# A change to a kernel

A Trainium2 kernel in raw Bass for eight cores. Each change is traced through the code before it is run; then its result is given, and at the end why.

## The inputs

From the reference program:

~~~python
kernel_name = 'mk_adaln_d1_jaxref_1024_45a2c3'
~~~

The reference program's inputs, by name, type and shape, before any split over the cores:

~~~text
L0_attn_X: float32 [8, 2048, 1024]
L0_attn_Wq: float32 [1024, 1024]
L0_attn_Wk: float32 [1024, 1024]
L0_attn_Wv: float32 [1024, 1024]
L0_attn_W_G: float32 [1024, 1024]
L0_attn_W_O: float32 [1024, 1024]
L0_ffn_W1: float32 [1024, 4096]
L0_ffn_b1: float32 [4096]
L0_ffn_quantum_phases: float32 [4096]
L0_ffn_quantum_weights_real: float32 [4096]
L0_ffn_quantum_weights_imag: float32 [4096]
L0_ffn_W2: float32 [4096, 1024]
L0_ffn_b2: float32 [1024]
L0_c: float32 [8, 1024]
L0_wmod: float32 [1024, 6144]
~~~

## The kernel

This version passes the check below. Parts that the changes do not touch are left out, as marked.

~~~python
import numpy as np
import ml_dtypes
from contextlib import ExitStack
import concourse.bass as bass
import concourse.mybir as mybir
from concourse.bass_utils import run_bass_kernel_spmd
F32 = mybir.dt.float32
BF16 = mybir.dt.bfloat16
AF = mybir.ActivationFunctionType
ALU = mybir.AluOpType
AX = mybir.AxisListType
S, D, H, DH = 2048, 1024, 8, 128
# ... lines 13 to 20 left out
def host_constants():
    cst = {}
    cst["id_bf"] = np.eye(128, dtype=np.float32).astype(ml_dtypes.bfloat16)
# ... lines 24 to 37 left out
N_X = len(STREAM)
STREAM += [("x2", i) for i in range(16)]
ITEM = {key: i for i, key in enumerate(STREAM)}
MODSEG = {"sa": 0, "ca": 1, "ga": 2, "sb": 3, "cb": 4, "gb": 5}
COLUMN = {key: i for i, key in enumerate([(nm, k) for nm in ("ga", "sb", "cb", "gb") for k in range(8)])}
def stream_table():
    slot, nth, behind = [], [], {}
    count, last = [0] * 8, [None] * 8
    for i in range(len(STREAM)):
        s = i % 8 if i < N_EARLY else (i - N_EARLY) % 4 if i < N_X + 8 else (i - N_X) % 2
        slot.append(s)
        nth.append(count[s])
        if last[s] is not None:
            behind[i] = last[s]
        count[s] += 1
        last[s] = i
    return slot, nth, behind
def row_slot_table():
    place = {}
    for k in range(8):
        place[("ga", k)] = k
        place[("wo", k)] = k if k < 4 else k + 4
    for nm in ("sb", "cb"):
        for k in range(8):
            place[(nm, k)] = (0, 1, 8, 9)[k % 4]
    for k in range(8):
        place[("gb", k)] = (2, 3, 0, 1, 0, 1, 8, 9)[k]
    table, count = {}, [0] * 12
    for key, slot in place.items():
        table[key] = (slot, count[slot])
        count[slot] += 1
    return table
WO_DVE, WO_POOL = (4, 5, 0, 2, 6), (1, 3, 7)
# ... lines 71 to 77 stand in the diff
    order = [("hT", 0, dk) for dk in range(8)] + [("vg", 0, j) for j in range(16)]
# ... lines 79 to 100 stand in the diff
    wide = order.index(("wo", 3, 7)) + 1
    for t in range(NT):
        if t > 0:
            order += [("w1", t, fk) for fk in range(32)]
        if t == 0:
            order += [("w2", 0, m) for m in range(8)]
        else:
            for m in range(8):
                order.append(("w2", t, m))
    table, count = {}, [0] * 8
    for i, key in enumerate(order):
        b = i % 8 if i < first else (i - first) % 3 if i < wide else (i - wide + 3) % 8
        table[key] = (b, count[b])
        count[b] += 1
    return table, order
def build_program():
    nc = bass.Bass("TRN2", target_bir_lowering=False)
    X_h = nc.dram_tensor("L0_attn_X", [S, D], F32, kind="ExternalInput").ap()
    Wq_h = nc.dram_tensor("Wq_by_head", [D, D], F32, kind="ExternalInput").ap()
    Wk_h = nc.dram_tensor("Wk_by_head", [D, D], F32, kind="ExternalInput").ap()
    Wv_h = nc.dram_tensor("L0_attn_Wv", [D, D], F32, kind="ExternalInput").ap()
    Wg_h = nc.dram_tensor("L0_attn_W_G", [D, D], F32, kind="ExternalInput").ap()
    Wo_h = nc.dram_tensor("L0_attn_W_O", [D, D], F32, kind="ExternalInput").ap()
    W1_h = nc.dram_tensor("L0_ffn_W1", [D, DFF], F32, kind="ExternalInput").ap()
    W2_h = nc.dram_tensor("L0_ffn_W2", [DFF, D], F32, kind="ExternalInput").ap()
    vec_h = nc.dram_tensor("vecs", [128, 128], F32, kind="ExternalInput").ap()
    b2_h = nc.dram_tensor("L0_ffn_b2", [1, D], F32, kind="ExternalInput").ap()
    c_h = nc.dram_tensor("c_row", [1, D], F32, kind="ExternalInput").ap()
    wmT_h = nc.dram_tensor("wmod_T", [6 * D, D], F32, kind="ExternalInput").ap()
    cst_h = {}
    for name, arr in host_constants().items():
        dt = BF16 if arr.dtype == ml_dtypes.bfloat16 else F32
        cst_h[name] = nc.dram_tensor(name, list(arr.shape), dt, kind="ExternalInput").ap()
# ... lines 134 to 143 left out
    wo = at("wo", 65536, [128, 8, 1024], BF16)
    v_sb = at("v_sb", 81920, [128, 4, 1024], BF16)
    g_sb = at("g_sb", 90112, [128, 4, 1024], BF16)
    gT = [at(f"gT{i}", 98304 + 8192 * i, [128, 8, 512], BF16) for i in range(2)]
# ... lines 148 to 152 left out
    A = 131072
# ... lines 154 to 163 left out
    gated = [at(f"gated{i}", A + 27648 + 1024 * i, [128, 4, 128], BF16) for i in range(3)]
# ... lines 165 to 186 left out
    C = 208896
    id_bf = at("id_bf_sb", C, [128, 128], BF16)
# ... lines 189 to 220 left out
    banks, order = bank_table()
    with ExitStack() as ctx:
        def sem(name):
            return ctx.enter_context(nc.semaphore(name))
        psum = [ctx.enter_context(nc.psum_tensor(f"pb{i}", [128, 512], F32)) for i in range(8)]
# ... lines 226 to 255 left out
        s_v = sem("s_dve_chain")
        s_full = [sem(f"s_bank{i}_full") for i in range(8)]
        s_free = [sem(f"s_bank{i}_copied") for i in range(8)]
        s_qarg = sem("s_quantum_args")
        s_qsin = sem("s_quantum_sines")
        s_silu = sem("s_silu_done")
        s_lnv = sem("s_ln_var_ready")
        s_lns = sem("s_ln_std_ready")
        s_qdone = sem("s_quantum_done")
        s_bcol = sem("s_second_mod_columns")
        s_wg = [sem(f"s_wg{k}_loaded") for k in range(8)]
        s_wqk = [sem(f"s_wqk_head{h}_loaded") for h in range(8)]
        s_w1 = [sem(f"s_w1q{q}_loaded") for q in range(4)]
        s_w2 = [sem(f"s_w2q{q}_loaded") for q in range(4)]
        s_sc = sem("s_scores_mm")
        s_ktp = sem("s_kT_mm")
        s_mask = sem("s_scores_masked")
        s_ktm = sem("s_kT_copied")
        s_kv = sem("s_kv_mm")
        s_m3 = sem("s_m123_ready")
        s_m4 = sem("s_m4_ready")
        s_mb = sem("s_mb_cast")
        s_mp = sem("s_mp_cast")
        s_av = sem("s_av_mm")
        s_gsq = sem("s_gn_squares")
        s_gstd = sem("s_gn_std")
        s_gated = sem("s_gated_ready")
        s_xl = [sem(f"s_xres{i}_loaded") for i in range(3)]
        s_st = [sem(f"s_xres{i}_stored") for i in range(3)]
        s_l2v = sem("s_ln2_var_ready")
        s_l2s = sem("s_ln2_std_ready")
        s_sin = sem("s_sin_ready")
# ... lines 288 to 293 stand in the diff
            eng.wait_ge(s_full[b], u + 1)
        def wait_copied(eng, key):
            b, u = banks[key]
            eng.wait_ge(s_free[b], u + 1)
        def bank(key):
            return psum[banks[key][0]]
        def sem_full(key):
            return s_full[banks[key][0]]
        def sem_copied(key):
            return s_free[banks[key][0]]
        with nc.Block("blk") as blk:
            @blk.sync
            def _(sync):
                def issue(key):
                    kind, k = key
                    i = ITEM[key]
                    dst = slots[slot_of[i]]
                    if kind in MODSEG:
                        src = wmT_h[MODSEG[kind] * 1024 + k * 128:MODSEG[kind] * 1024 + (k + 1) * 128, :]
                    elif kind == "x":
                        src = X_h[k * 128:(k + 1) * 128, :]
                    else:
                        for e in (2 * k, 2 * k + 1):
                            sync.wait_ge(s_st[e % 3], 16 * (e // 3 + 1))
                        src = x2_h[k * 128:(k + 1) * 128, :]
                    if i in behind:
                        sync.wait_ge(s_cons, behind[i] + 1)
                    sync.dma_start(dst[:, :], src).then_inc(s_ld[slot_of[i]], 16)
                def res_load(n):
                    e = n % 32
                    rows, cs = slice((e // 2) * 128, (e // 2 + 1) * 128), slice((e % 2) * 512, (e % 2 + 1) * 512)
                    if n >= 32:
                        sync.wait_ge(s_st[e % 3], 16 * (e // 3 + 1))
                        src = x2_h[rows, cs]
                    else:
                        src = X_h[rows, cs]
                    sync.dma_start(xres[n % 3][:, :], src).then_inc(s_xl[n % 3], 16)
                def res_store(n):
                    e = n % 32
                    rows, cs = slice((e // 2) * 128, (e // 2 + 1) * 128), slice((e % 2) * 512, (e % 2 + 1) * 512)
                    if n < 32:
                        wait_copied(sync, ("wo", e // 8, e % 8))
                        dst = x2_h[rows, cs]
                    else:
                        sync.wait_ge(s_outr, e + 1)
                        dst = out_h[rows, cs]
                    sync.dma_start(dst, xres[n % 3][:, :]).then_inc(s_st[n % 3], 16)
                    if 3 <= n + 2 < 64:
                        sync.wait_ge(s_st[(n - 1) % 3], 16 * ((n - 1) // 3 + 1))
                        res_load(n + 2)
                def transposed(tt):
                    for c in range(4):
                        last = ("x", 4 * tt + c) if tt < 4 else ("x2", 4 * (tt - 4) + c)
# ... lines 347 to 352 stand in the diff
                    first_x(c)
                for key in STREAM[:N_EARLY]:
                    issue(key)
                for k in range(8):
                    if k == 4:
                        sync.wait_ge(s_x0n, 4)
                    sync.dma_start(wvf[k][:, :], Wv_h[k * 128:(k + 1) * 128, :]).then_inc(s_wvf[k], 16)
                for c in range(4):
                    issue(("x", 4 + c))
# ... lines 362 to 369 stand in the diff
                transposed(2)
# ... lines 371 to 389 stand in the diff
                            issue(("x2", 4 * t + 4 + c))
                    for m in range(8):
                        if t < 3 and m == 0:
                            wait_full(sync, ("w1", t, 31))
                            transposed(5 + t)
                        res_store(32 + 8 * t + m)
                for i in range(3):
                    sync.wait_ge(s_st[i], 16 * len(range(i, 64, 3)))
            @blk.gpsimd
            def _(gpsimd):
                def head_weights(h):
                    for dst, src in ((wq, Wq_h), (wk, Wk_h)):
                        gpsimd.dma_start(dst[:, h, :, :], src[h * 128:(h + 1) * 128, :]
                                         ).then_inc(s_wqk[h], 16)
                def centre_right(k):
                    gpsimd.wait_ge(s_vm, k + 1)
                    gpsimd.tensor_tensor(wv[:, k, 512:1024].rearrange("p (h d) -> p h d", h=4),
                                         wvf[k][:, 512:1024].rearrange("p (h d) -> p h d", h=4),
                                         vmean[:, k, 4:8].unsqueeze(2).to_broadcast([128, 4, 128]),
                                         ALU.add).then_inc(s_wvp, 1)
                def row_load(nm, k):
                    slot, _ = row_of[(nm, k)]
                    if nm in MODSEG:
                        src = wmT_h[MODSEG[nm] * 1024 + k * 128:MODSEG[nm] * 1024 + (k + 1) * 128, :]
                    else:
                        src = Wo_h[k * 128:(k + 1) * 128, :]
                    gpsimd.dma_start(rows[slot][:, :], src).then_inc(s_lr[slot], 16)
                def summed(nm, k):
                    gpsimd.wait_ge(s_col, COLUMN[(nm, k)] + 1)
                def wo_scale_pool(k):
                    slot, nth = row_of[("wo", k)]
                    gpsimd.wait_ge(s_lr[slot], 16 * (nth + 1))
                    gpsimd.tensor_tensor(wo[:, k, :], rows[slot][:, :], ga[:, :], ALU.mult).then_inc(s_wop, 1)
# ... lines 423 to 453 left out
                for k in (4, 5):
                    row_load("wo", k)
                wait_full(gpsimd, ("k", 7))
                for k in (6, 7):
                    row_load("wo", k)
                for k in range(4):
                    summed("ga", k)
                    row_load("wo", k)
# ... lines 462 to 482 left out
                wait_full(gpsimd, ("wo", 1, 7))
# ... lines 484 to 511 left out
                gpsimd.wait_ge(s_gated, 32)
                w2_quarter(0)
                wait_full(gpsimd, ("wo", 3, 7))
# ... lines 515 to 517 left out
            def _(tensor):
                pos = [0]
                def take(key):
                    assert order[pos[0]] == key, (order[pos[0]], key)
                    pos[0] += 1
                    b, u = banks[key]
                    if u > 0:
                        tensor.wait_ge(s_free[b], u)
                    return psum[b]
                def transposes_h(tt, dk):
                    p = take(("hT", tt, dk))
                    if dk == 0:
                        tensor.wait_ge(s_cons, ITEM[("x", 4 * tt + 3)] + 1)
                    for c in range(4):
                        mm = tensor.matmul(p[:, c * 128:(c + 1) * 128], hpre[:, c, dk * 128:(dk + 1) * 128],
                                           id_bf[:, :], start=True, stop=True)
                    mm.then_inc(sem_full(("hT", tt, dk)), 1)
                def first_transposes():
                    p = [take(("hT", 0, dk)) for dk in range(8)]
                    for c in range(4):
                        tensor.wait_ge(s_x0n, c + 1)
                        for dk in range(8):
                            mm = tensor.matmul(p[dk][:, c * 128:(c + 1) * 128],
                                               hpre[:, c, dk * 128:(dk + 1) * 128],
                                               id_bf[:, :], start=True, stop=True)
                            if c == 3:
                                mm.then_inc(sem_full(("hT", 0, dk)), 1)
                def first_vg(w):
                    js = range(8) if w == "g" else range(8, 16)
                    p = {}
                    for dk in range(8):
# ... lines 549 to 558 left out
                        for j in js:
                            _, half, c = vg_kind(0, j)
                            if dk == 0:
                                p[j] = take(("vg", 0, j))
                            mm = tensor.matmul(p[j][:, :], hT0[:, dk, c * 128:(c + 1) * 128],
                                               wt[:, dk, half * 512:(half + 1) * 512],
                                               start=(dk == 0), stop=(dk == 7))
                            if dk == 7:
                                mm.then_inc(sem_full(("vg", 0, j)), 1)
# ... lines 568 to 575 left out
                def vg(t, j):
                    w, half, c = vg_kind(t, j)
                    p = take(("vg", t, j))
                    wt = wv if w == "v" else wg
                    for dk in range(8):
# ... lines 581 to 585 left out
                        mm = tensor.matmul(p[:, :], hT_of(t)[:, dk, c * 128:(c + 1) * 128],
                                           wt[:, dk, half * 512:(half + 1) * 512],
                                           start=(dk == 0), stop=(dk == 7))
                    mm.then_inc(sem_full(("vg", t, j)), 1)
                def proj(name, wt, n):
                    t, h = n // 8, n % 8
                    p = take((name, n))
                    if t == 0:
                        tensor.wait_ge(s_wqk[h], 32)
                    for dk in range(8):
                        mm = tensor.matmul(p[:, :], wt[:, h, dk, :], hT_of(t)[:, dk, :],
                                           start=(dk == 0), stop=(dk == 7))
                    mm.then_inc(sem_full((name, n)), 1)
                def skt(n):
# ... lines 600 to 609 left out
                    for c in range(4):
                        mm = tensor.matmul(psum[3][:, c * 128:(c + 1) * 128], k[:, c, :], q[:, c, :],
                                           start=True, stop=True)
                    mm.then_inc(s_sc, 1)
                    if n > 0:
                        tensor.wait_ge(s_ktm, n)
                    for c in range(4):
                        mm = tensor.matmul(psum[4][:, c * 128:(c + 1) * 128], k[:, c, :], id_bf[:, :],
                                           start=True, stop=True)
                    mm.then_inc(s_ktp, 1)
                def kv(n):
                    h = n % 8
                    tensor.wait_ge(s_ktm, n + 1)
                    if n == 0:
                        for j in range(8, 16):
                            wait_copied(tensor, ("vg", 0, j))
                    if n > 0:
                        if n <= 24:
                            tensor.wait_ge(s_m4, n)
                        else:
                            tensor.wait_ge(s_m3, n)
                    for c in range(4 if n < 24 else 3):
                        mm = tensor.matmul(psum[5][:, c * 128:(c + 1) * 128], ktm[n % 2][:, c, :],
                                           v_sb[:, c, h * 128:(h + 1) * 128], start=True, stop=True)
                    mm.then_inc(s_kv, 1)
                def av(n):
                    t, h = n // 8, n % 8
                    p = psum[6 + n % 2]
                    tensor.wait_ge(s_mask, n + 1)
                    tensor.wait_ge(s_mb, n + 1)
                    if t > 0:
                        tensor.wait_ge(s_mp, n - 7)
                    if n >= 2:
                        tensor.wait_ge(s_gated, n - 1)
                    for c in range(4):
                        out = p[:, c * 128:(c + 1) * 128]
                        cross = t > 0 or c > 0
                        mm = tensor.matmul(out, abuf[n % 2][:, c, :], v_sb[:, c, h * 128:(h + 1) * 128],
                                           start=True, stop=not cross)
                        if cross:
# ... lines 650 to 668 stand in the diff
                    for h in range(8):
                        mm = tensor.matmul(p[:, :], gT[t % 2][:, h, c * 128:(c + 1) * 128],
                                           wo[:, h, half * 512:(half + 1) * 512],
                                           start=(h == 0), stop=(h == 7))
                    mm.then_inc(sem_full(("wo", t, g)), 1)
                def tail(t, j):
                    n0 = 8 * t
                    if j == 0:
# ... lines 677 to 691 stand in the diff
                        mm = tensor.matmul(p[:, :], act[:, fk, c * 128:(c + 1) * 128],
                                           w2[fk // 8][:, fk % 8, half * 512:(half + 1) * 512],
                                           start=(first and fk == fks[0]), stop=(last and fk == fks[-1]))
                    return mm
                tensor.wait_ge(s_crow, 16)
                tensor.wait_ge(s_ones, 1)
                for half in range(2):
                    tensor.matmul(psum[6 + half][:, :], ones[0:1, :], c_row[:, half * 512:(half + 1) * 512],
                                  start=True, stop=True).then_inc(s_crm, 1)
                tensor.wait_ge(s_id, 16)
                tensor.wait_ge(s_silu, 2)
                first_transposes()
                first_vg("g")
                first_vg("v")
                for t in range(NT):
                    for j in range(16 if t > 0 else 0):
                        tail(t - 1, j)
                        if t == 1 and j == 11:
                            gate_rows(0)
                        vg(t, j)
                    for s in range(8):
                        n = 8 * t + s
                        proj("q", wq, n)
                        if s >= 2:
# ... lines 716 to 723 stand in the diff
                        if t > 0:
                            out_proj(t - 1, s)
                        for dk in HT_STEP[s] if t == 0 else []:
                            transposes_h(1, dk)
                for t in range(NT):
                    for fk in range(32):
                        if t == 0:
                            tail(3, fk)
                            if fk % 8 == 0:
                                tensor.wait_ge(s_w1[fk // 8], 128)
                            if fk == 9:
                                gate_rows(1)
                        p = take(("w1", t, fk))
                        q, f = fk // 8, fk % 8
                        for dk in range(8):
                            if fk == 0:
                                tensor.wait_ge(s_h2, 8 * (t + 2) + dk + 1)
                            mm = tensor.matmul(p[:, :], w1[q][:, dk, f * 128:(f + 1) * 128], hT0[:, dk, :],
                                               start=(dk == 0), stop=(dk == 7))
                        mm.then_inc(sem_full(("w1", t, fk)), 1)
                        if t == 0 and 10 <= fk < 18:
                            out_proj(3, fk - 10)
                            if fk == 17:
                                tensor.wait_ge(s_mask, 32)
                                tensor.wait_ge(s_ktm, 32)
                                tensor.wait_ge(s_m3, 32)
                                tensor.wait_ge(s_gated, 32)
                                tensor.wait_ge(s_rowc, 4)
                    if t == 0:
                        down = [take(("w2", 0, m)) for m in range(8)]
                        for q in (1, 0):
                            tensor.wait_ge(s_w2[q], 128)
# ... lines 756 to 758 left out
                        for m in range(8):
                            for q in (2, 3):
# ... lines 761 to 763 left out
                                mm = w2_part(down[m], m, range(8 * q, 8 * q + 8), False, q == 3)
                            mm.then_inc(sem_full(("w2", 0, m)), 1)
                    else:
                        for m in range(8):
                            p = take(("w2", t, m))
                            for q in range(4):
                                if m == 0:
                                    tensor.wait_ge(s_act, 32 * t + 8 * q + 8)
                                mm = w2_part(p, m, range(8 * q, 8 * q + 8), q == 0, q == 3)
                            mm.then_inc(sem_full(("w2", t, m)), 1)
                assert pos[0] == len(order)
            @blk.scalar
            def _(scalar):
                def hT_copy(tt, dk):
                    key = ("hT", tt, dk)
                    wait_full(scalar, key)
                    scalar.activation(hT_of(tt)[:, dk, :], bank(key)[:, :], AF.Identity,
                                      bias=sa_c[:, dk:dk + 1], scale=ca_c[:, dk:dk + 1]
                                      ).then_inc(sem_copied(key), 1)
                def modulate(tt, dk):
                    sc, bi = (ca_c, sa_c) if tt < 4 else (cb_c, sb_c)
                    if dk == 0:
                        for c in range(4):
                            scalar.wait_ge(s_tr[c], 16 * (tt - 1))
                        if tt == 4:
                            scalar.wait_ge(s_bcol, 1)
                    scalar.activation(hT_of(tt)[:, dk, :], hT_of(tt)[:, dk, :], AF.Identity,
                                      bias=bi[:, dk:dk + 1], scale=sc[:, dk:dk + 1]).then_inc(s_h2, 1)
                def first_modulate(dk):
                    scalar.wait_ge(s_ca1, dk + 1)
                    scalar.wait_ge(s_cons, ITEM[("sa", dk)] + 1)
                    wait_copied(scalar, ("hT", 0, dk))
                    scalar.activation(hT0[:, dk, :], hT0[:, dk, :], AF.Identity,
                                      bias=sa_c[:, dk:dk + 1], scale=ca_c[:, dk:dk + 1]).then_inc(s_h0, 1)
                def centre_left(k):
                    scalar.wait_ge(s_vm, k + 1)
                    for h in range(4):
                        op = scalar.activation(wv[:, k, h * 128:(h + 1) * 128], wvf[k][:, h * 128:(h + 1) * 128],
                                               AF.Identity, bias=vmean[:, k, h:h + 1])
                    op.then_inc(s_wva, 1)
                def gate_copy(i, dst):
                    for half in range(2):
                        scalar.wait_ge(s_rowf, 2 * i + half + 1)
                        scalar.activation(dst[:, half * 512:(half + 1) * 512], psum[3 + half][:, :], AF.Copy
                                          ).then_inc(s_rowc, 1)
# ... lines 809 to 814 stand in the diff
                                      AF.Copy if w == "v" else AF.Silu).then_inc(sem_copied(key), 1)
                def k_copy(n):
                    key = ("k", n)
                    wait_full(scalar, key)
                    scalar.activation(kring[n % 2][:, :, :], bank(key)[:, :], AF.Copy
                                      ).then_inc(sem_copied(key), 1)
                def ktm_copy(n):
                    scalar.wait_ge(s_ktp, n + 1)
                    scalar.activation(ktm[n % 2][:, :, :], psum[4][:, :], AF.Copy,
                                      scale=cols[:, n % 8:n % 8 + 1]).then_inc(s_ktm, 1)
                def squares(n):
                    p = psum[6 + n % 2]
                    scalar.wait_ge(s_av, n + 1)
                    for c in range(4):
                        op = scalar.activation(junk[:, c, :], p[:, c * 128:(c + 1) * 128], AF.Square,
                                               accum_out=ss[:, n % 2, c:c + 1])
                    op.then_inc(s_gsq, 1)
                    scalar.wait_ge(s_gsq, n + 1)
                    scalar.activation(gstd[:, n % 2, :], ss[:, n % 2, :], AF.Sqrt,
                                      bias=cols[:, 9 + n % 8:10 + n % 8], scale=1.0 / 128.0
                                      ).then_inc(s_gstd, 1)
                def m4_cast(n):
                    h = n % 8
                    scalar.wait_ge(s_m4, n + 1)
                    scalar.activation(mp[:, h, :], mst[:, h, :], AF.Copy, scale=GAMMA_C[h]
                                      ).then_inc(s_mp, 1)
                def m_cast(n):
# ... lines 842 to 852 stand in the diff
                                      ).then_inc(s_lns, 1)
                def ln2_std(t):
                    scalar.wait_ge(s_l2v, 4 * (t + 1))
                    scalar.activation(std2[:, 4 * t:4 * t + 4], mv2[:, 4 * t:4 * t + 4, 1], AF.Sqrt,
                                      bias=cols[:, 8:9]).then_inc(s_l2s, 1)
                def tail_before(t, j):
                    n0 = 8 * t
                    if j == 0:
                        ktm_copy(n0 + 7)
                        squares(n0 + 6)
                        if t < 3:
# ... lines 864 to 880 stand in the diff
                scalar.dma_start(c_row[:, :], c_h).then_inc(s_crow, 16)
                scalar.dma_start(cols[:, :], cst_h["cols"]).then_inc(s_cols, 16)
                scalar.dma_start(id_bf[:, :], cst_h["id_bf"]).then_inc(s_id, 16)
                scalar.dma_start(vecs[:, :], vec_h).then_inc(s_vecs, 16)
                scalar.dma_start(keep[:, :], cst_h["keep"]).then_inc(s_keep, 16)
                for half in range(2):
                    scalar.wait_ge(s_crm, half + 1)
                    scalar.activation(silu_r[:, half * 512:(half + 1) * 512], psum[6 + half][:, :], AF.Silu
                                      ).then_inc(s_silu, 1)
                scalar.wait_ge(s_cols, 16)
                for c in range(4):
                    scalar.wait_ge(s_x0v, c + 1)
                    scalar.activation(stdA[:, c:c + 1], mvA[:, c, 1:2], AF.Sqrt, bias=cols[:, 8:9]
                                      ).then_inc(s_x0s, 1)
                for dk in range(8):
                    wait_full(scalar, ("hT", 0, dk))
                    scalar.activation(hT0[:, dk, :], bank(("hT", 0, dk))[:, :], AF.Copy
                                      ).then_inc(sem_copied(("hT", 0, dk)), 1)
                for dk in range(8):
                    first_modulate(dk)
                    if dk == 2:
                        scalar.wait_ge(s_qarg, 1)
                        scalar.activation(quant[:, 4, 0:64], quant[:, 2, 0:64], AF.Sin).then_inc(s_qsin, 1)
                        scalar.activation(dummy[:, 0:1], cols[:, 0:1], AF.Silu)
                for j in range(8):
                    vg_copy(0, j)
                for k in range(3, 8):
                    centre_left(k)
                for t in range(NT):
                    for j in range(16) if t > 0 else range(12, 16):
                        if t > 0:
                            tail_before(t - 1, j)
                        if t == 1 and j == 11:
                            gate_copy(0, ga)
                        vg_copy(t, j)
                        if t > 0:
                            tail_behind(t - 1, j)
                        if t == 1 and j == 14:
                            ln_std(2)
                        if t == 2 and j == 9:
                            ln_std(3)
                    for s in range(8):
                        n = 8 * t + s
                        if s >= 1:
                            ktm_copy(n - 1)
                        if s >= 2:
# ... lines 927 to 934 stand in the diff
                        if t == 0 and s == 2:
                            ln_std(1)
                        if t == 0:
                            for dk in HT_STEP[s]:
                                hT_copy(1, dk)
                        else:
                            for dk in MOD_STEP[s]:
                                modulate(t + 1, dk)
                for t in range(NT):
                    for fk in range(32):
                        key, n = ("w1", t, fk), 32 * t + fk
                        if t == 0:
                            tail_before(3, fk)
                        if t == 0 and fk == 9:
                            gate_copy(1, gb)
                        wait_full(scalar, key)
                        if n >= 2:
                            wait_copied(scalar, ("w1", (n - 2) // 32, (n - 2) % 32))
                        scalar.activation(u_b[n % 2][:, :], bank(key)[:, :], AF.Sin,
                                          bias=be_c[:, fk:fk + 1], scale=0.1).then_inc(s_sin, 1)
                        if t == 0:
                            tail_behind(3, fk)
                    if t == 0:
                        ln2_std(3)
                    if t < 3:
                        for dk in range(8):
                            modulate(5 + t, dk)
            @blk.vector
            def _(vector):
                chained = [0]
                def after(inst):
                    chained[0] += 1
# ... lines 967 to 1057 left out
                def clamp_column(nm, col, dg):
# ... lines 1059 to 1063 left out
                    vector.tensor_mul(dg[:, :, :], id_bf[:, :].unsqueeze(1).to_broadcast([128, 8, 128]),
                                      col[:, :].unsqueeze(2).to_broadcast([128, 8, 128])).then_inc(s_diag, 1)
                def wo_scale(k):
                    x = row_loaded("wo", k)
                    vector.tensor_mul(wo[:, k, :], x[:, :], ga[:, :]).then_inc(s_wod, 1)
# ... lines 1069 to 1080 left out
                def first_v_copy(j):
# ... lines 1082 to 1084 left out
                    vector.tensor_copy(v_sb[:, c, half * 512:(half + 1) * 512], bank(key)[:, :]
                                       ).then_inc(sem_copied(key), 1)
                def q_copy(n):
                    key = ("q", n)
                    wait_full(vector, key)
                    vector.tensor_copy(qring[n % 3][:, :, :],
                                       bank(key)[:, :].rearrange("p (c d) -> p c d", c=4)
                                       ).then_inc(sem_copied(key), 1)
                def mask(n):
                    h = n % 8
                    vector.wait_ge(s_sc, n + 1)
                    vector.tensor_mul(abuf[n % 2][:, :, :],
                                      psum[3][:, :].rearrange("p (c d) -> p c d", c=4),
                                      maskg[:, h, :].unsqueeze(1).to_broadcast([128, 4, 128])
                                      ).then_inc(s_mask, 1)
                def states(n):
                    t, h = n // 8, n % 8
                    ch = chain[n % 2]
                    vector.wait_ge(s_kv, n + 1)
                    if n >= 2:
                        vector.wait_ge(s_mb, n - 1)
                    if t > 0:
                        vector.wait_ge(s_mp, n - 7)
                    for c in range(4 if t < 3 else 3):
                        dst = ch[:, c, :] if c < 3 else mst[:, h, :]
                        kv = psum[5][:, c * 128:(c + 1) * 128]
                        if t == 0 and c == 0:
                            op = vector.tensor_copy(dst, kv)
                        else:
                            src = mst[:, h, :] if c == 0 else ch[:, c - 1, :]
                            op = vector.scalar_tensor_tensor(dst, src, GAMMA_C[h], kv, ALU.mult, ALU.add)
                        if c < 2:
                            after(op)
                        elif c == 2:
                            op.then_inc(s_m3, 1)
                            if t < 3:
                                vector.wait_ge(s_m3, n + 1)
                        else:
                            op.then_inc(s_m4, 1)
                def gate(n):
                    h = n % 8
# ... lines 1126 to 1132 stand in the diff
                                                         grs[:, n % 2, c:c + 1],
                                                         g_sb[:, c, h * 128:(h + 1) * 128],
                                                         ALU.mult, ALU.mult)
                    op.then_inc(s_gated, 1)
                def residual(t, g):
                    key, n = ("wo", t, g), 8 * t + g
                    xr = xres[n % 3]
                    wait_full(vector, key)
                    vector.wait_ge(s_xl[n % 3], 16 * (n // 3 + 1))
                    vector.tensor_add(xr[:, :], bank(key)[:, :], xr[:, :]).then_inc(sem_copied(key), 1)
                    wait_copied(vector, key)
                    op = vector.bn_stats(st6w[:, g % 2, :], xr[:, :])
                    if g % 2 == 1:
                        after(op)
                        vector.bn_aggr(mv2[:, 4 * t + g // 2, :], st6w[:, :, :]).then_inc(s_l2v, 1)
                def tail(t, j):
                    n0 = 8 * t
                    if j == 0:
                        mask(n0 + 7)
                        gate(n0 + 6)
                        if t >= 1:
                            ln2_reciprocal(t - 1)
                    elif j == 1:
                        states(n0 + 7)
                    elif j == 3:
                        gate(n0 + 7)
                def from_stream(t):
                    return lambda c: loaded(("x", 4 * t + c))
                def in_slots(t):
                    return lambda c: slots[slot_of[ITEM[("x", 4 * t + c)]]]
                first_stats(0)
                for c in range(1, 4):
# ... lines 1165 to 1235 left out
                for t in range(NT):
                    if t == 2:
                        ln2_reciprocal(3)
                    for fk in range(32):
# ... lines 1240 to 1246 left out
                        vector.scalar_tensor_tensor(tb[:, :], u_b[n % 2][:, :], ap_c[:, fk:fk + 1],
                                                    bank(key)[:, :], ALU.mult, ALU.add
                                                    ).then_inc(sem_copied(key), 1)
# ... lines 1250 to 1264 left out
                    for m in range(8):
# ... lines 1266 to 1271 left out
                        vector.tensor_mul(tb[:, :], bank(key)[:, :], gb[:, cs]).then_inc(sem_copied(key), 1)
# ... lines 1273 to 1278 left out
def kernel(**inputs):
# ... lines 1280 to 1303 left out
    for b in range(8):
# ... lines 1305 to 1308 left out
        in_maps.append(m)
    res = run_bass_kernel_spmd(nc, in_maps, core_ids=list(range(8)))
    return np.stack([np.asarray(r["OUT"]) for r in res.results], axis=0)
~~~

## The check

Each version is built for the chip and then run in the instruction-level simulator with its race detector on. The run must end, and the outputs must be finite and agree with the reference within bounds. A version can fail by a data race, a semaphore race, a deadlock, NaN or inf, wrong values, a read of memory that it has not written, or a refusal by the build. The simulator fills memory that was never written with NaN and refuses most reads of bytes that still belong to an earlier tile.

## Change 1, to the kernel above

~~~diff
--- before.py
+++ after.py
@@ -71,7 +71,6 @@
 def vg_kind(t, j):
     first, second = ("g", "v") if t == 0 else ("v", "g")
     return (first if j < 8 else second), (j % 8) // 4, j % 4
-TAIL_GT = {1: 4, 3: 5, 5: 6, 9: 7}
 HT_STEP = [[], [], [], [], [], [0, 1], [2, 3, 4], [5, 6, 7]]
 MOD_STEP = [[], [], [0], [1], [2, 3], [4], [5, 6], [7]]
 def bank_table():
@@ -79,22 +78,16 @@
     first = len(order)
     for t in range(NT):
         for j in range(16 if t > 0 else 0):
-            if j in TAIL_GT:
-                order.append(("gT", 8 * (t - 1) + TAIL_GT[j]))
             order.append(("vg", t, j))
         for s in range(8):
             n = 8 * t + s
             order.append(("q", n))
-            if s >= 4:
-                order.append(("gT", n - 4))
             order.append(("k", n))
             if t > 0:
                 order.append(("wo", t - 1, s))
             if t == 0:
                 order += [("hT", 1, dk) for dk in HT_STEP[s]]
     for fk in range(32):
-        if fk in TAIL_GT:
-            order.append(("gT", 24 + TAIL_GT[fk]))
         order.append(("w1", 0, fk))
         if 10 <= fk < 18:
             order.append(("wo", 3, fk - 10))
@@ -288,6 +281,7 @@
         s_act = sem("s_act_ready")
         s_outr = sem("s_out_ready")
         s_tr = [sem(f"s_hpre{c}_transposed") for c in range(4)]
+        s_gtr = [sem(f"s_gated{i}_transposed") for i in range(3)]
         s_h2 = sem("s_h_modulated_in_place")
         def wait_full(eng, key):
             b, u = banks[key]
@@ -347,6 +341,13 @@
                         sync.wait_ge(s_cons, ITEM[last] + 1)
                         sync.dma_start_transpose(hT_of(tt)[:, :, c * 128:(c + 1) * 128], hpre[:, c, :]
                                                  ).then_inc(s_tr[c], 16)
+                def gated_transposed(n):
+                    sync.wait_ge(s_gated, n + 1)
+                    if n % 8 == 0 and n >= 16:
+                        wait_full(sync, ("wo", n // 8 - 2, 7))
+                    sync.dma_start_transpose(
+                        gT[(n // 8) % 2][:, n % 8, :].rearrange("p (c d) -> p c d", c=4),
+                        gated[n % 3][:, :, :].rearrange("p c d -> p (c d)")).then_inc(s_gtr[n % 3], 16)
                 def first_x(c):
                     sync.dma_start(x0[c][:, :], X_h[c * 128:(c + 1) * 128, :]).then_inc(s_x0[c], 16)
                 for c in range(4):
@@ -362,8 +363,12 @@
                 sync.wait_ge(s_qdone, 1)
                 for n in range(3):
                     res_load(n)
+                for n in range(2):
+                    gated_transposed(n)
                 for c in range(4):
                     issue(("x", 8 + c))
+                for n in range(2, 8):
+                    gated_transposed(n)
                 wait_full(sync, ("k", 7))
                 sync.wait_ge(s_wod, len(WO_DVE))
                 sync.wait_ge(s_wop, len(WO_POOL))
@@ -371,19 +376,33 @@
                 for c in range(4):
                     issue(("x", 12 + c))
                 for g in range(8):
+                    if g >= 2:
+                        gated_transposed(6 + g)
                     res_store(g)
+                for n in (14, 15):
+                    gated_transposed(n)
                 wait_full(sync, ("k", 15))
                 transposed(3)
                 for i in range(4):
                     issue(("x2", i))
                 for g in range(8):
+                    if g >= 2:
+                        gated_transposed(14 + g)
                     res_store(8 + g)
+                for n in (22, 23):
+                    gated_transposed(n)
                 wait_full(sync, ("k", 23))
                 transposed(4)
                 for i in range(4, 8):
                     issue(("x2", i))
-                for g in range(16):
+                for g in range(8):
+                    if g >= 2:
+                        gated_transposed(22 + g)
                     res_store(16 + g)
+                for n in (30, 31):
+                    gated_transposed(n)
+                for g in range(8):
+                    res_store(24 + g)
                 for t in range(NT):
                     if 1 <= t < 3:
                         for c in range(4):
@@ -650,19 +669,12 @@
                             st = mp[:, h, :] if c == 0 else mb[:, c - 1, :]
                             mm = tensor.matmul(out, qring[n % 3][:, c, :], st, start=False, stop=True)
                     mm.then_inc(s_av, 1)
-                def gated_T(n):
-                    p = take(("gT", n))
-                    tensor.wait_ge(s_gated, n + 1)
-                    for c in range(4):
-                        mm = tensor.matmul(p[:, c * 128:(c + 1) * 128], gated[n % 3][:, c, :], id_bf[:, :],
-                                           start=True, stop=True)
-                    mm.then_inc(sem_full(("gT", n)), 1)
                 def out_proj(t, g):
                     c, half = g // 2, g % 2
                     p = take(("wo", t, g))
                     if g == 0:
-                        for h in range(8):
-                            wait_copied(tensor, ("gT", 8 * t + h))
+                        for i in range(3):
+                            tensor.wait_ge(s_gtr[i], 16 * len(range(i, 8 * t + 8, 3)))
                         if t == 0:
                             tensor.wait_ge(s_wod, len(WO_DVE))
                             tensor.wait_ge(s_wop, len(WO_POOL))
@@ -677,15 +689,9 @@
                         av(n0 + 6)
                         skt(n0 + 7)
                     elif j == 1:
-                        gated_T(n0 + 4)
                         kv(n0 + 7)
                     elif j == 3:
                         av(n0 + 7)
-                        gated_T(n0 + 5)
-                    elif j == 5:
-                        gated_T(n0 + 6)
-                    elif j == 9:
-                        gated_T(n0 + 7)
                 def w2_part(p, m, fks, first, last):
                     c, half = m // 2, m % 2
                     for fk in fks:
@@ -716,8 +722,6 @@
                             av(n - 2)
                         if s >= 1:
                             skt(n - 1)
-                        if s >= 4:
-                            gated_T(n - 4)
                         proj("k", wk, n)
                         if s >= 1:
                             kv(n - 1)
@@ -809,6 +813,8 @@
                 def vg_copy(t, j):
                     w, half, c = vg_kind(t, j)
                     key = ("vg", t, j)
+                    if t > 0 and j == 8:
+                        scalar.wait_ge(s_gated, 8 * t)
                     wait_full(scalar, key)
                     dst = v_sb if w == "v" else g_sb
                     scalar.activation(dst[:, c, half * 512:(half + 1) * 512], bank(key)[:, :],
@@ -842,11 +848,6 @@
                     scalar.wait_ge(s_m3, n + 1)
                     scalar.activation(mb[:, :, :], chain[n % 2][:, :, :], AF.Copy,
                                       scale=GAMMA_C[n % 8]).then_inc(s_mb, 1)
-                def gT_copy(n):
-                    key = ("gT", n)
-                    wait_full(scalar, key)
-                    scalar.activation(gT[(n // 8) % 2][:, n % 8, :], bank(key)[:, :], AF.Copy
-                                      ).then_inc(sem_copied(key), 1)
                 def ln_std(b):
                     scalar.wait_ge(s_lnv, b)
                     scalar.activation(stdA[:, :], mvA[:, :, 1], AF.Sqrt, bias=cols[:, 8:9]
@@ -864,17 +865,10 @@
                             m4_cast(n0 + 6)
                         if t >= 1:
                             ln2_std(t - 1)
-                    elif j == 1:
-                        gT_copy(n0 + 4)
                     elif j == 3:
                         squares(n0 + 7)
                         if t < 3:
                             m4_cast(n0 + 7)
-                        gT_copy(n0 + 5)
-                    elif j == 5:
-                        gT_copy(n0 + 6)
-                    elif j == 9:
-                        gT_copy(n0 + 7)
                 def tail_behind(t, j):
                     if j == 1:
                         m_cast(8 * t + 7)
@@ -927,8 +921,6 @@
                             squares(n - 2)
                             if t < 3:
                                 m4_cast(n - 2)
-                        if s >= 4:
-                            gT_copy(n - 4)
                         k_copy(n)
                         if s >= 1:
                             m_cast(n - 1)
@@ -1126,7 +1118,7 @@
                     vector.wait_ge(s_gstd, n + 1)
                     after(vector.reciprocal(grs[:, n % 2, :], gstd[:, n % 2, :]))
                     if n >= 3:
-                        wait_full(vector, ("gT", n - 3))
+                        vector.wait_ge(s_gtr[n % 3], 16 * (n // 3))
                     for c in range(4):
                         op = vector.scalar_tensor_tensor(gated[n % 3][:, c, :],
                                                          psum[6 + n % 2][:, c * 128:(c + 1) * 128],
~~~

### Trace

**Step 1. The diff, hunk by hunk.**
- `TAIL_GT` goes, and so do the ("gT", n) keys in `bank_table`, so the three-bank ring (banks 0 to 2) is renumbered.
- A new `s_gtr`, three semaphores, one per `gated` buffer.
- `gated_transposed(n)` on sync: a DMA transpose from `gated[n % 3]` to `gT[(n // 8) % 2][:, n % 8, :]`.
- Sync program: calls for n = 0..31 among the loads, `transposed` and `res_store`.
- Tensor: `gated_T` and its calls go; `out_proj` waits on `s_gtr`.
- Scalar: `gT_copy` and its calls go; `vg_copy` gains `scalar.wait_ge(s_gated, 8 * t)` at j == 8.
- Vector: `gate(n)` waits on `s_gtr[n % 3]` instead of the gT bank.

**Step 2. Layout and legality.** The old product gave gT[p, c*128+i] = gated[i, c, p], because the moving operand was the identity. The new source is [128, 512] and the destination [128, 4, 128], so out[p, c, i] = in[i, c*128+p], the same map. `transposed` already uses this form: a [128, 1024] source, a [128, 8, 128] destination. The Trainium skill's DMA page asks for a 2-byte dtype, partitions in multiples of 16, 32-byte alignment, an SBUF destination and an HWDGE issuer. BF16, 128 partitions, gT at 98304 + 8192*i + 1024*h, gated at 158720 + 1024*i and the sync queue meet these.

**Step 3. Can two transposing streams overlap?** That page warns of silent corruption between streams. Both `transposed` and `gated_transposed` issue from sync, which is one stream. The printed scalar and gpsimd code has no DMA transpose.

**Step 4. Semaphore counts.** Transposes with residue i finish one at a time, provided n+3 cannot be issued while n is in flight. `gate(n)` waits for `16 * (n // 3)`. For n = 3 that is 16 (transpose 0), for n = 16 it is 80 (1, 4, 7, 10, 13), for n = 31 it is 160 (ten earlier ones). Transpose n waits for `s_gated` ≥ n+1, after that gate. So one DMA at a time uses each semaphore, and partial increments cannot mix.
`out_proj(t, 0)` waits for `16 * len(range(i, 8t+8, 3))`: t = 0 gives 48, 48, 32; t = 3 gives 176, 176, 160. All are reachable and cover every n < 8t+8.

**Step 5. Reuse of gT.** Transpose 16 rewrites `gT[0]`, read by `out_proj(0, 0..7)`. `wait_full(sync, ("wo", n // 8 - 2, 7))` gives ("wo", 0, 7) for n = 16 and ("wo", 1, 7) for n = 24. TensorE matmuls complete in program order, so this covers g = 0..6 too. Transposes 17 to 23 follow that wait on sync. For w2, gpsimd's printed wait on ("wo", 3, 7) comes after PE has waited for all 32 transposes.

**Step 6. Reuse of g_sb.** For t > 0, j = 8..15 writes `g_sb`, and the gates of the previous t read it. The removed scalar wait on gT 8t-1 stood at j == 9 and ordered the half-1 copies. The new wait at j == 8 asks for `s_gated` ≥ 8t, that is, gate 8t-1 done, before any of them. Can it block? Gate 7 runs on vector at tail j == 3; it needs av(7) and squares(7), both at j == 3 on PE and scalar. Nothing printed there waits on the copies from j = 8.

**Step 7. Other waits that went with `gT_copy`.**
- `gstd[n % 2]`: squares(n) waits for av(n), which waits for `s_gated` n-1, so gate n-2 has read it.
- `mb`: m_cast(n-1) follows squares(n-2), so av(n-2) has read it.
- v_sb: half 1 is rewritten from j = 4, after av(8t-1) on PE at j == 3.
- qring: q(n) becomes full only after PE has issued and finished av(n-3).
- abuf: mask(n-1) follows gate(n-3), hence av(n-3).
None of these rested on the copy.

**Step 8. Renumbered banks: a cycle?** For t > 0 the step order is q, k, wo, so each waits for its own kind from one step earlier: residual, q_copy or k_copy of step s-1. Steps s < 4 already had that pattern. At t = 0, q6 waits for k5, k6 for hT(1,0), hT(1,3) for q6, hT(1,4) for k6, q7 for hT(1,2), k7 for hT(1,3). The k_copy(6) needs squares(4), whose av(4) precedes k6 on PE. The hT copies of step 6 need m_cast(5), whose kv(5) precedes them on PE. After `wide` the banks run 3..7 then 0..2 as before, and the eight w2 takes are distinct. The table and the takes dropped the same keys, so the order assert agrees.

**Step 9. Does sync deadlock, early part?** Transposes 0 and 1 come after `s_qdone` and before x 8..11. Gates 0 and 1 belong to about steps 2 and 3. x8 needs x4 consumed through `behind`, and block 1 needs `ln_std(1)`, placed at t = 0, s == 2. Would vector need x8 before gate 1? The lines are left out; the printed sign is `ln_std(2)` at t == 1, j == 14, far later.
Gate 5 needs transpose 2, hence x4..x7 consumed. PE's `transposes_h(1, 0)` at s = 5 needs x7 consumed before step 6, which precedes gate 5.

**Step 10. Sync, middle and last trips.** Transposes 2..7 precede the wait on `s_wod`. Gate 7 is at t = 1, j == 3, while ga is made at j == 11, so that wait was later anyway. In t = 1, gate 11 (s = 5) needs transpose 8, which needs `transposed(2)` and stores 0 and 1. `modulate(2, 0)` at s == 2 needs `transposed(2)` already. Residual g needs its load from `res_store(g-2)`, which sits behind transpose 4+g (gate of step g-2). No cycle.
Gate 19 needs transpose 16, behind `transposed(3)` and stores 8, 9; gate 27 needs 24, behind `transposed(4)` and stores 16, 17. Gate 31 (fk 3) needs 28, behind store 21, a residual of t = 3. Transposes 30 and 31 stand before stores 24..31, whose out_proj starts at fk = 10 and needs them. That order is necessary and present.

**Step 11. Is gT or gated claimed by others?** The gT write now may start near s = 2 rather than s = 4. Early buffers over gT, if any, are in omitted lines. `s_gated` ≥ 1 already implies av(0), hence the v projection and all weight centring. A later buffer over `gated` would have to follow the last transpose; PE's w1 matmuls after fk 10 follow all of `s_gtr`. The FFN layout is left out.

**Step 12. Weighing.** No fault appears in printed lines. The riskiest new access is the asynchronous read of `gated[n % 3]` against the rewrite by gate n+3, closed by `vector.wait_ge(s_gtr[n % 3], 16 * (n // 3))`. The remaining doubt is a hang from the later issue of x 8..11, which the omitted vector loop decides. The forecast is that the version passes.

Verdict before the run: it passes the check (chance of passing: 80 in 100).

### Result

The version passed the check. It also gave the right result on a Trainium2 chip.

## Why change 1 passed

A near version failed with a data race:

~~~text
RaceCondition: Single-core race (core 0)
WRITE(g_sb_53) without proper synchronization with prior op READ(g_sb_53) which is DVE instruction #470, but this WRITE is only synchronized with DVE instructions through #468.
Prior Instruction I-7859 : DVE TensorScalarPtr out=[dt.bfloat16@gated2_84_set:[[512, 128], [1, 128]]] in=[dt.float32@pb7_set:[[512, 128], [1, 128]], dt.float32@grs_152_set+4:[[8, 128], [1, 1]], dt.bfloat16@g_sb_53_set+896:[[4096, 128], [1, 128]]] op0=AluOpType.mult reverse0=False op1=AluOpType.mult reverse1=False apply_transpose=False is_tensor_scalar_addr=False is_scalar_tensor_tensor=True is_tensor_tensor_scan=False negate_second_output=False 
[cut]
~~~

From that version to this one:

~~~diff
--- before.py
+++ after.py
@@ -814,4 +814,6 @@
                     w, half, c = vg_kind(t, j)
                     key = ("vg", t, j)
+                    if t > 0 and j == 8:
+                        scalar.wait_ge(s_gated, 8 * t)
                     wait_full(scalar, key)
                     dst = v_sb if w == "v" else g_sb
~~~

The place most easily broken was `g_sb`, which `gate` reads and the next trip's `vg_copy` rewrites. Before the change, `gT_copy` made ScalarE wait for a PE transpose that itself waited on `s_gated`. For n = 8t-1 this stood at j == 9, ahead of the half-1 copies at j = 12 to 15. Moving the transposes to the sync queue removed that chain. The added `scalar.wait_ge(s_gated, 8 * t)` at j == 8 restores it: a count of 8t means gates 0 to 8t-1 have finished.

The near version lacks only those lines. Its message names a DVE read of `g_sb` at +896 into gated2 from pb7. Head 7, an odd n and n % 3 == 2 fit only gate 23. The only printed write of `g_sb` after gate 23 that overlaps this read is `vg_copy(3, 12)`, which covers columns 512 to 1023 of c = 0. Its writer was ordered only through DVE #468, and the read is #470.

The rule comes from the message and the code: a write needs a semaphore path from the earlier reader on the other engine. Another new risk, rewriting `gated` under an asynchronous DMA read, is closed by `vector.wait_ge(s_gtr[n % 3], 16 * (n // 3))`.

The trace in hindsight. Step 6 decided it. Step 10's "store 21, a residual of t = 3" is true of the loop trip, not of the key: store 21 waits for `("wo", 2, 5)`, computed in loop trip t = 3. Step 5 is false for quarter 0 in "For w2, gpsimd's printed wait on ("wo", 3, 7)": `w2_quarter(0)` stands before that wait, behind `gpsimd.wait_ge(s_gated, 32)`. Steps 7 (abuf), 9 and 11 lean on left-out vector order or layout; step 9 also takes x8's predecessor from an unprinted stream. The simulator pass settles the doubts about a hang and about overlapping buffers for the simulated run, and the chip run gave the right result.

To carry over. When a copy is moved from a compute engine to a DMA queue, list the later writes on the old engine that its removed waits also ordered, and check that each still has a semaphore path from the reader.
